# A change to a kernel

A Trainium2 kernel in Tile for eight cores. Each change is traced through the code before it is run; then its result is given, and at the end why.

## The inputs

From the reference program:

~~~python
kernel_name = 'mk_decoder_postln_d1_seqx_r8_4095b5'
~~~

The reference program's inputs, by name, type and shape, before any split over the cores:

~~~text
x: bfloat16 [64, 128, 128]
ctx_1024: bfloat16 [64, 120, 128]
L0_attn_Wq: bfloat16 [128, 128]
L0_attn_bq: bfloat16 [128]
L0_attn_Wk: bfloat16 [128, 128]
L0_attn_bk: bfloat16 [128]
L0_attn_Wv: bfloat16 [128, 128]
L0_attn_bv: bfloat16 [128]
L0_attn_Wo: bfloat16 [128, 128]
L0_attn_bo: bfloat16 [128]
L0_xattn_ln_m_g: bfloat16 [128]
L0_xattn_ln_m_b: bfloat16 [128]
L0_xattn_ln_l_g: bfloat16 [128]
L0_xattn_ln_l_b: bfloat16 [128]
L0_xattn_Wq: bfloat16 [128, 1024]
L0_xattn_Wkv: bfloat16 [128, 2048]
L0_xattn_Wout: bfloat16 [1024, 128]
L0_ffn_gate_w: bfloat16 [8, 128]
L0_ffn_w_gate: bfloat16 [8, 128, 176]
L0_ffn_w_up: bfloat16 [8, 128, 176]
L0_ffn_w_down: bfloat16 [8, 176, 128]
L0_ffn_sw_gate: bfloat16 [128, 352]
L0_ffn_sw_up: bfloat16 [128, 352]
L0_ffn_sw_down: bfloat16 [352, 128]
~~~

## The kernel

This version passes the check below. Parts that the changes do not touch are left out, as marked.

~~~python
from concourse import mybir
NB = 8
NP = NB // 2
H = 16
EPS = 1e-5
FP = mybir.dt.float32
BF = mybir.dt.bfloat16
HF = mybir.dt.float16
I32 = mybir.dt.int32
ACTF = mybir.ActivationFunctionType
ALU = mybir.AluOpType
AX = mybir.AxisListType
DEN_LO = 1e-30
DEN_HI = 1e20
def input_shard_spec():
    c = ("core_a", "core_b", "hbm")
    return {"x": (c, None, None), "ctx_1024": (c, None, None)}
def kernel(tc, ins, outs):
    nc = tc.nc
    out = outs[0]
    with (
        tc.sbuf_pool(name="w", bufs=1) as W,
# ... lines 23 to 25 left out
    ):
        PE, ACT, DVE, POOL = "PE", "ACT", "DVE", "POOL"
        clock = {PE: 0.0, ACT: 0.0, DVE: 0.0, POOL: 0.0}
        tokens = {"S": [0.0] * 2, "mm": [0.0] * 2, "av": [0.0] * 2, "pT": [0.0] * 3, "o": [0.0] * 2, "sg": [0.0] * 5}
        done = {}
        tasks = []
        state = {"cur": None, "chain": True}
        LAT = 190.0
        WINDOW = 120.0
        class Task:
            def __init__(self, gen, prio, at):
                self.gen, self.prio, self.ready, self.eng, self.block, self.end = gen, prio, at, None, None, at
        def width(ap):
            n = 1
            for d in ap.shape[1:]:
                n *= d
            return n
        def cost(eng, name, k):
            if eng == PE:
                n = width(k["rhs"]) if "rhs" in k else 128
                c = max(16.0, 0.515 * n)
                return c / 3.0 if "rhs" in k and k["lhsT"].shape[0] == 32 else c
            if "out" not in k:
                return 77.0
            n = width(k["out"])
            ins_ = [v for v in k.values() if hasattr(v, "shape") and hasattr(v, "dtype")]
            wide = any(v.dtype in (FP, I32) and width(v) > 8 for v in ins_)
            if eng == ACT:
                return 52.0 + 0.833 * n + (40.0 if name == "activation" else 0.0)
            if eng == DVE:
                if name == "reciprocal":
                    return 66.0 + 6.2 * n
                if name == "bn_stats":
                    return 202.0
                return 66.0 + (1.04 if wide else 0.52) * n
            if name == "tensor_scalar":
                return 150.0 + 4.8 * n
# ... lines 63 to 66 left out
            def __init__(self, eng, real):
                self.eng, self.real = eng, real
            def __getattr__(self, name):
                fn = getattr(self.real, name)
                def call(*args, **k):
                    r = fn(*args, **k)
                    book(self.eng, cost(self.eng, name, k))
                    return r
                return call
        def book(eng, c):
            t = state["cur"]
            base = t.ready if t is not None else 0.0
            start = max(clock[eng], base)
            clock[eng] = start + c
            if t is not None and state["chain"]:
                t.end = max(t.end, start + c)
        T, V, A, G = (Recorder(e, r) for e, r in ((PE, nc.tensor), (DVE, nc.vector), (ACT, nc.scalar), (POOL, nc.gpsimd)))
        def pick(n, wide=True):
            t = state["cur"]
            ready = t.end + LAT
            ends = {ACT: max(clock[ACT], ready) + 52.0 + 0.833 * n, DVE: max(clock[DVE], ready) + 66.0 + (1.04 if wide else 0.52) * n}
            return min(ends, key=ends.get)
        def copy(eng, out, in_):
            (A.copy if eng == ACT else V.tensor_copy)(out=out, in_=in_)
        def spawn(gen, prio, at=0.0):
            tasks.append(Task(gen, prio, at))
        def drive(stop=None):
            while tasks and (stop is None or stop not in done):
                best = None
                for t in tasks:
                    start = t.ready
                    if t.block is not None:
                        if t.block[0] == "tok":
                            if not tokens[t.block[1]]:
                                continue
                            start = max(start, tokens[t.block[1]][0])
                        else:
                            if any(k not in done for k in t.block[1]):
                                continue
                            start = max([start] + [done[k] for k in t.block[1]])
                    if t.eng is not None:
                        start = max(start, clock[t.eng])
                    t.start = start
                cand = [t for t in tasks if t.block is None or (tokens[t.block[1]] if t.block[0] == "tok" else all(k in done for k in t.block[1]))]
                assert cand, [(t.block, t.prio) for t in tasks]
                first = min(t.start for t in cand)
                best = min((t for t in cand if t.start <= first + WINDOW), key=lambda t: t.prio)
                if best.block is not None:
                    best.ready = max(best.ready, tokens[best.block[1]][0] if best.block[0] == "tok" else max(done[k] for k in best.block[1]))
                    best.block = None
                state["cur"] = best
                best.end = max(best.end, best.ready - LAT)
                y = next(best.gen, tasks)
                state["cur"] = None
                best.ready = max(best.ready, best.end + LAT)
                best.eng = None
                if y is tasks:
                    tasks.remove(best)
                elif isinstance(y, tuple):
                    best.block = y
                    best.eng = y[2] if len(y) > 2 else None
                else:
                    best.eng = y
        def grab(tag, name=None, dt=FP, eng=PE):
            yield ("tok", tag, eng)
            tokens[tag].pop(0)
            if name is None:
                return None
            return PS.tile([128, 1024 if tag == "S" or dt != FP else 512], dt, name=name, tag=tag)
        def give(tag):
            tokens[tag].append(state["cur"].end + LAT)
            tokens[tag].sort()
        def mark(key):
            done[key] = state["cur"].end + LAT
        def until(*keys):
            if any(k not in done for k in keys):
                yield ("key", keys)
            else:
                state["cur"].ready = max([state["cur"].ready] + [done[k] for k in keys])
        ident = W.tile([128, 128], BF, name="ident")
        identh = W.tile([128, 128], HF, name="identh")
# ... lines 148 to 151 left out
        warm = W.tile([128, 512], BF, name="warm")
        nc.vector.memset(warm[:], 0.0)
        x_sb = P.tile([128, NB, 128], BF, name="x_sb")
        wqkvo = W.tile([128, 4, 128], BF, name="wqkvo")
        bias_in = W.tile([128, 8], BF, name="bias_in")
        bo_row = W.tile([1, 128], BF, name="bo_row")
        ctx_sb = P.tile([128, NB, 128], BF, name="ctx_sb")
        xr = ins["x"][:].rearrange("b t d -> t b d")
        cr = ins["ctx_1024"][:].rearrange("b t d -> t b d")
        nc.scalar.preload_act_table(ACTF.Softplus)
        def load_bias(eng, i, n):
            eng.dma_start(out=bias_in[:, i:i + 1], in_=ins[n][:].rearrange("(p o) -> p o", o=1))
# ... lines 164 to 169 left out
        wq_n = W.tile([128, 1024], BF, name="wq_n")
        wkv_n = W.tile([128, 2048], BF, name="wkv_n")
# ... lines 172 to 178 left out
        wout = W.tile([128, 8, 128], BF, name="wout")
        nc.sync.dma_start(out=wout[:], in_=ins["L0_xattn_Wout"][:].rearrange("(k p) d -> p k d", p=128))
        gw_n = W.tile([8, 128], BF, name="gw_n")
        nc.sync.dma_start(out=gw_n[:], in_=ins["L0_ffn_gate_w"][:, :])
        wg = W.tile([128, 1760], BF, name="wg")
        wu = W.tile([128, 1760], BF, name="wu")
        wd = W.tile([128, 14, 128], BF, name="wd")
# ... lines 186 to 196 left out
        hm = W.tile([128, 16], FP, name="hm")
# ... lines 198 to 202 left out
        m4 = W.tile([128, 4], FP, name="m4")
        nc.vector.tensor_reduce(out=m4[:], in_=hm[:].rearrange("p (g j) -> p j g", j=4), axis=AX.X, op=ALU.add)
        m4b = W.tile([128, 4, 256], BF, name="m4b")
        nc.gpsimd.tensor_copy(out=m4b[:], in_=m4[:].unsqueeze(2).to_broadcast([128, 4, 256]))
        causal = W.tile([128, 128], BF, name="causal")
# ... lines 208 to 210 left out
        mask64 = W.tile([128, 64], BF, name="mask64")
        nc.vector.tensor_copy(out=mask64[0:64, :], in_=causal[0:64, 0:64])
        nc.vector.tensor_copy(out=mask64[64:128, :], in_=causal[64:128, 64:128])
        vs = P.tile([128, NB, H, 9], BF, name="vs")
# ... lines 215 to 220 left out
        ones_row = W.tile([1, 128], BF, name="ones_row")
        nc.vector.memset(ones_row[:], 1.0)
        ones_col = W.tile([128, 1], FP, name="ones_col")
        nc.vector.memset(ones_col[:], 1.0)
        nhalf = W.tile([128, 16], FP, name="nhalf")
        nc.vector.memset(nhalf[:], -0.5)
        eps1 = W.tile([128, 1], FP, name="eps1")
        nc.vector.memset(eps1[:], EPS)
        eps2 = W.tile([128, 1], FP, name="eps2")
        nc.vector.memset(eps2[:], EPS * EPS)
        esel = W.tile([8, 128], HF, name="esel")
# ... lines 232 to 236 left out
        def transpose(o, i, n=128):
            T.transpose(o, i, (identh if i.dtype == HF else ident)[0:n, 0:n])
        ordered = {mybir.EngineType.PE, mybir.EngineType.DVE, mybir.EngineType.Activation}
        region = tc.manual_schedule(engines=ordered)
        region.__enter__()
        warm_ps = PS.tile([128, 1024], FP, name="warm_ps", tag="S")
        for i in range(8):
            nc.tensor.matmul(warm_ps[:, (i % 2) * 512:(i % 2 + 1) * 512], lhsT=warm[:, 0:128], rhs=warm[:], start=True, stop=True)
        wT = W.tile([128, 4, 128], BF, name="wT")
        xT = P.tile([128, NB, 128], BF, name="xT")
        qsp = P.tile([128, NB * 128], BF, name="qsp")
        ksp = P.tile([128, NB * 128], BF, name="ksp")
        qexp = P.tile([128, NP, 4, 256], BF, name="qexp")
        ktok = P.tile([64, NB, 128], BF, name="ktok")
        def weight_transposes(i0, n):
            wT_ps = yield from grab("mm", "wT_ps", BF)
            for i in range(n):
                transpose(wT_ps[:, i * 128:(i + 1) * 128], wqkvo[:, i0 + i, :])
            yield DVE
            V.tensor_copy(out=wT[:, i0:i0 + n, :].rearrange("p a b -> p (a b)"), in_=wT_ps[:, 0:n * 128])
            give("mm")
            mark(("wT", i0))
        def x_transposes(p):
            xT_ps = yield from grab("av", "xT_ps", BF)
            for b in range(2):
                transpose(xT_ps[:, b * 128:(b + 1) * 128], x_sb[:, 2 * p + b, :])
            yield DVE
            V.tensor_copy(out=xT[:, 2 * p:2 * p + 2, :].rearrange("p b t -> p (b t)"), in_=xT_ps[:, 0:256])
            give("av")
        def project(p):
            xTp = xT[:, 2 * p:2 * p + 2, :].rearrange("p b t -> p (b t)")
            cols = slice(p * 256, (p + 1) * 256)
            pp = yield from grab("mm", "pp")
            for i in range(2):
                T.matmul(pp[:, i * 256:(i + 1) * 256], lhsT=wT[:, i, :], rhs=xTp, start=True, stop=True)
            for i, dst in ((0, qsp), (1, ksp)):
                yield ACT
                A.activation(out=dst[:, cols], in_=pp[:, i * 256:(i + 1) * 256], func=ACTF.Softplus, bias=bias_in[:, i:i + 1])
                if i == 0:
                    mark(("q", p))
            give("mm")
            mark(("proj", p))
        def expand(p):
            yield DVE
            V.tensor_tensor(out=qexp[:, p, :, :], in0=qsp[:, p * 256:(p + 1) * 256].unsqueeze(1).to_broadcast([128, 4, 256]), in1=m4b[:], op=ALU.mult)
            mark(("expand", p))
        def project_v(p):
            ps2 = slice(2 * p, 2 * p + 2)
            yield from until(("wT", 2))
            vp = yield from grab("mm", "vp")
            for b in range(2):
# ... lines 288 to 291 left out
            give("mm")
            yield from until(("proj", p))
            kt_ps = yield from grab("av", "kt_ps", BF)
            for b in range(2):
                transpose(kt_ps[0:64, b * 128:(b + 1) * 128], ksp[:, (2 * p + b) * 128:(2 * p + b) * 128 + 64])
            e = pick(256, False)
            yield e
            copy(e, ktok[:, ps2, :].rearrange("p b t -> p (b t)"), kt_ps[0:64, 0:256])
            give("av")
            mark(("vproj", p))
        def stat_tiles(name, n):
            return (R.tile([128, n, 6], FP, name=name + "_st", tag=name + "_st"),
                    R.tile([128, n, 2], FP, name=name + "_mv", tag=name + "_mv"))
        def stats(ys, st, mv, rows=128):
            yield DVE
            for b, y in enumerate(ys):
                V.bn_stats(out=st[0:rows, b, :], in_=y)
            yield DVE
            for b in range(len(ys)):
                V.bn_aggr(out=mv[0:rows, b, :], in_=st[0:rows, b, :])
        def rstd_act(mv, n, mul, add, name, rows=128):
            t = R.tile([128, n], FP, name=name + "_t", tag=name + "_t")
            r = R.tile([128, n], FP, name=name, tag=name)
            yield ACT
            A.activation(out=t[0:rows, :], in_=mv[0:rows, :, 1], func=ACTF.Ln, scale=mul, bias=add[0:rows, :])
            yield ACT
            A.activation(out=r[0:rows, :], in_=t[0:rows, :], func=ACTF.Exp, scale=-0.5)
            return r
        def rstd_pow(mv, n, name):
            t = R.tile([128, n], FP, name=name + "_t", tag=name + "_t")
            r = R.tile([128, n], FP, name=name, tag=name)
            yield POOL
            G.tensor_scalar(out=t[:], in0=mv[:, :, 1], scalar1=EPS, scalar2=None, op0=ALU.add)
            G.tensor_tensor(out=r[:], in0=t[:], in1=nhalf[:, 0:n], op=ALU.pow)
            return r
        def normalise(eng, o, y, mv, r, b, rows=128):
            eng.tensor_scalar(out=o, in0=y, scalar1=mv[0:rows, b, 0:1], scalar2=r[0:rows, b:b + 1], op0=ALU.subtract, op1=ALU.mult)
        kvT = P.tile([128, NB, 256], HF, name="kvT")
        nc.gpsimd.memset(kvT[:, :, 248:256], 0.0)
        x1 = P.tile([128, NB, 128], FP, name="x1")
        def scores(p, hh, pm):
            b0 = 2 * p
            s_ps = yield from grab("S", "s_ps")
            for r in range(2):
                rg = hh * 2 + r
                rows = slice(32 * rg, 32 * rg + 32)
                for b in range(2):
                    for c in range(2):
# ... lines 340 to 350 left out
        def self_attention(p):
            b0 = 2 * p
            pm = R.tile([128, 4, 2, 4, 64], BF, name="pm", tag="pm")
            yield from until(("expand", p), ("proj", p), ("xl", p - 1))
            for hh in range(2):
                spawn(scores(p, hh, pm), state["cur"].prio, state["cur"].ready)
            yield from until(("vproj", p))
            kv_ps = yield from grab("mm", "kv_ps")
            for b in range(2):
# ... lines 360 to 362 left out
            kvm = R.tile([128, 2, H, 9], BF, name="kvm", tag="kvm")
# ... lines 364 to 367 left out
            give("mm")
            yield from until(("pm", p, 0), ("pm", p, 1))
            o_ps = yield from grab("av", "o_ps")
            for b in range(2):
                t0 = (b0 + b) * 128
                T.matmul(o_ps[64:128, b * 144:(b + 1) * 144], lhsT=qsp[:, t0 + 64:t0 + 128],
                         rhs=kvm[:, b, :, :].rearrange("p h e -> p (h e)"), start=True, stop=False, tile_position=(0, 64), skip_group_check=True)
                for h in range(H):
                    for c in range(2):
                        rows = slice(64 * c, 64 * c + 64)
                        T.matmul(o_ps[rows, b * 144 + h * 9:b * 144 + (h + 1) * 9],
                                 lhsT=pm[rows, h // 4, b, h % 4, :], rhs=vs[rows, b0 + b, h, :],
# ... lines 380 to 382 left out
            rd = R.tile([128, 2 * H], FP, name="rd", tag="rd")
            V.reciprocal(out=rd[:], in_=ov[:, :, 8])
            yield DVE
            oa = R.tile([128, 2, 128], BF, name="oa", tag="oa")
# ... lines 387 to 392 left out
            oT = R.tile([128, 256], BF, name="oT", tag="oT")
            e = pick(256, False)
            yield e
            if e == ACT:
                A.activation(out=oT[:], in_=oT_ps[:, 0:256], func=ACTF.Identity, bias=bias_in[:, 2:3])
            else:
                V.tensor_scalar(out=oT[:], in0=oT_ps[:, 0:256], scalar1=bias_in[:, 2:3], scalar2=None, op0=ALU.add)
            give("mm")
            yield from until(("wT", 3))
            a_ps = yield from grab("av", "a_ps")
            for b in range(2):
                T.matmul(a_ps[:, b * 128:(b + 1) * 128], lhsT=ones_row[:], rhs=bo_row[:], start=True, stop=False)
                T.matmul(a_ps[:, b * 128:(b + 1) * 128], lhsT=oT[:, b * 128:(b + 1) * 128], rhs=wT[:, 3, :], start=False, stop=True)
            yield DVE
            y1 = R.tile([128, 2, 128], FP, name="y1", tag="y1")
            V.tensor_tensor(out=y1[:], in0=a_ps[:, 0:256].rearrange("p (b d) -> p b d", b=2), in1=x_sb[:, b0:b0 + 2, :], op=ALU.add)
            give("av")
            st, mv = stat_tiles("a", 2)
            yield from stats([y1[:, b, :] for b in range(2)], st, mv)
            yield from until("ln")
            r12 = yield from rstd_act(mv, 2, 1.0 + EPS, eps2, "r12")
            spawn(residual(b0, y1, mv), state["cur"].prio + 1, state["cur"].ready)
            yield DVE
            xl = R.tile([128, 2, 128], HF, name="xl", tag="xl")
            for b in range(2):
                normalise(V, xl[:, b, :], y1[:, b, :], mv, r12, b)
            mark(("xl", p))
            lT_ps = yield from grab("mm", "lT_ps", HF)
# ... lines 421 to 427 left out
            mark(("lat", p))
        def residual(b0, y1, mv):
            r1 = yield from rstd_act(mv, 2, 1.0, eps1, "r1")
            yield POOL
            for b in range(2):
                normalise(G, x1[:, b0 + b, :], y1[:, b, :], mv, r1, b)
            mark(("x1", b0 // 2))
        wqT = W.tile([128, 8, 128], BF, name="wqT")
        wkT = W.tile([128, 8, 128], BF, name="wkT")
        mqk = W.tile([128, H, 128], HF, name="mqk")
        def merge_transposes(dst, src, key):
            t_ps = yield from grab("mm", "t_ps", BF)
            for k in range(8):
                transpose(t_ps[:, k * 128:(k + 1) * 128], src[:, k * 128:(k + 1) * 128])
            e = pick(1024, False)
            yield e
            copy(e, dst[:].rearrange("p a b -> p (a b)"), t_ps[:])
            give("mm")
            mark(key)
        def merge(q, dst, key):
            yield from until("wqT", "wkT")
            m_ps = yield from grab("S", "m_ps")
            for k in range(4):
                for o in range(2):
                    rows = slice(64 * o, 64 * o + 64)
                    T.matmul(m_ps[:, o * 512 + k * 128: o * 512 + (k + 1) * 128],
                             lhsT=wqT[rows, q * 4 + k, :], rhs=wkT[rows, q * 4 + k, :], start=True, stop=True)
# ... lines 455 to 458 left out
            give("S")
            mark((key, q))
        cn = P.tile([128, NB, 128], HF, name="cn")
        cst = P.tile([128, NB, 6], FP, name="cst")
        cmv = P.tile([128, NB, 2], FP, name="cmv")
        def context(g, pool_from):
            bs = slice(4 * g, 4 * g + 4)
            for b in range(4):
                yield DVE
                V.bn_stats(out=cst[0:120, 4 * g + b, :], in_=ctx_sb[0:120, 4 * g + b, :])
            yield DVE
            for b in range(4):
                V.bn_aggr(out=cmv[0:120, 4 * g + b, :], in_=cst[0:120, 4 * g + b, :])
            yield from until("ln")
            crs = yield from rstd_act(cmv[:, bs, :], 4, 1.0, eps1, "crs", 120)
            for p in range(2):
                on_pool = 2 * p >= pool_from
                yield POOL if on_pool else DVE
                for b in range(2 * p, 2 * p + 2):
                    normalise(G if on_pool else V, cn[0:120, 4 * g + b, :], ctx_sb[0:120, 4 * g + b, :], cmv[:, bs, :], crs, b, 120)
                spawn(context_transpose(2 * g + p), state["cur"].prio, state["cur"].end + LAT)
        def context_transpose(p):
            cT_ps = yield from grab("av", "cT_ps", HF)
            for b in range(2):
                transpose(cT_ps[:, b * 128:b * 128 + 120], cn[0:120, p * 2 + b, :], 120)
            yield DVE
            V.tensor_scalar(
                out=kvT[:, p * 2:(p + 1) * 2, 128:248],
                in0=cT_ps[:, 0:256].rearrange("p (b t) -> p b t", b=2)[:, :, 0:120],
                scalar1=bias_in[:, 3:4], scalar2=bias_in[:, 4:5], op0=ALU.mult, op1=ALU.add)
            give("av")
            mark(("ctx", p))
        NV = 3
        vbs = [P.tile([128, 2, H, 65], BF, name=f"vb{i}") for i in range(NV)]
        for v in vbs:
            nc.gpsimd.memset(v[:, :, :, 64:65], 1.0)
        rden = P.tile([128, NB, H], FP, name="rden")
        x2b = P.tile([128, NB, 128], HF, name="x2b")
        x2T = P.tile([128, NB * 128], HF, name="x2T")
        v2 = P.tile([128, NB], FP, name="v2")
        gwT = W.tile([128, 8], BF, name="gwT")
        qps, obs, y2s = {}, {}, {}
        slow = []
        def q_unit(p, j, m, dt):
            if j == 0:
                qps[p] = R.tile([128, H, 2, 128], dt, name="qp", tag="qp")
            q_ps = yield from grab("mm", "q_ps")
            for i in range(2):
                T.matmul(q_ps[:, i * 256:(i + 1) * 256], lhsT=m[:, 2 * j + i, :], rhs=kvT[:, 2 * p:2 * p + 2, 0:128], start=True, stop=True)
            e = pick(512)
            yield e
            copy(e, qps[p][:, 2 * j:2 * j + 2, :, :].rearrange("p h b t -> p (h b t)"), q_ps[:])
            give("mm")
            mark(("qp", p, j))
        def v_unit(bb, k):
            hf, kt = k // 2, k % 2
            rows = 120 if kt else 128
            v_ps = yield from grab("mm", "v_ps")
            T.matmul(v_ps[0:rows, :], lhsT=kvT[:, bb, kt * 128:kt * 128 + rows],
                     rhs=wkv_n[:, 1024 + hf * 512: 1024 + (hf + 1) * 512], start=True, stop=True)
            e = pick(512)
            yield e
            copy(e, vbs[bb % NV][0:rows, kt, hf * 8:(hf + 1) * 8, 0:64], v_ps[0:rows, :].rearrange("p (h e) -> p h e", h=8))
            give("mm")
            mark(("v", bb, k))
# ... lines 524 to 540 left out
        def head_group(n):
            bb, hg = n // 4, n % 4
            p, b = bb // 2, bb % 2
            yield from until(("qp", p, 2 * hg + 1), ("qp", p, 2 * hg), ("ctx", p))
            if hg == 0:
                yield from grab("o", eng=None)
                obs[bb] = R.tile([128, H, 64], HF, name="o", tag="o")
                mark(("batch", bb))
            s_ps = yield from grab("S", "s2_ps")
            if n + 1 < 4 * NB:
                spawn(head_group(n + 1), state["cur"].prio, state["cur"].ready)
            for kt in range(2):
                T.matmul(s_ps[:, kt * 512:(kt + 1) * 512], lhsT=kvT[:, bb, kt * 128:(kt + 1) * 128],
# ... lines 554 to 557 left out
            pT = R.tile([128, 2, 4, 128], BF, name="pT", tag="pT", bufs=3)
            A.activation(out=pT[:].rearrange("p k h q -> p (k h q)"), in_=s_ps[:], func=ACTF.Exp, scale=0.125)
            give("S")
            yield from until(("v", bb, hg // 2 * 2), ("v", bb, hg // 2 * 2 + 1))
            yield from av_part(bb, hg, pT)
            if hg == 3:
                mark(("batch_end", bb))
                yield from finish(bb)
        def head_group_max(bb, hg):
            p, b = bb // 2, bb % 2
            if hg == 0:
                obs[bb] = R.tile([128, H, 64], BF, name="o_s", tag="o")
# ... lines 570 to 573 left out
            mx = R.tile([128, 4], FP, name="mx_s", tag="mx_s")
            V.tensor_reduce(out=mx[:], in_=sv[:, :, 0:248], axis=AX.X, op=ALU.max)
            V.tensor_scalar(out=mx[:], in0=mx[:], scalar1=-0.125, scalar2=None, op0=ALU.mult)
            pr = R.tile([128, 4, 256], BF, name="pr_s", tag="pr_s")
            pt_ps = yield from grab("mm", "pt_ps", BF)
            ptv = pt_ps[:].rearrange("p (k h q) -> p k h q", k=2, h=4)
            for h in range(4):
                A.activation(out=pr[:, h, 0:248], in_=sv[:, h, 0:248], func=ACTF.Exp, scale=0.125, bias=mx[:, h:h + 1])
                for kt, rows in ((0, 128), (1, 120)):
                    transpose(ptv[0:rows, kt, h, :], pr[:, h, kt * 128:kt * 128 + rows])
            yield from grab("pT")
            pT = R.tile([128, 2, 4, 128], BF, name="pT_s", tag="pT", bufs=3)
# ... lines 586 to 590 left out
        def finish(bb):
# ... lines 592 to 596 left out
            for k in range(8):
                transpose(oT2_ps[:, k * 128:(k + 1) * 128], of[:, k * 128:(k + 1) * 128])
            if not slow:
                give("o")
            oT2 = R.tile([128, 8, 128], dt, name="oT2", tag="oT2")
            e = pick(1024, False)
            yield e
            copy(e, oT2[:].rearrange("p k q -> p (k q)"), oT2_ps[:])
            give("av")
            w_ps = yield from grab("av", "w_ps")
            for k in range(8):
                T.matmul(w_ps[:, 0:128], lhsT=oT2[:, k, :], rhs=wout[:, k, :], start=(k == 0), stop=(k == 7))
            yield from until(("x1", p))
            yield DVE
            if b == 0:
                y2s[p] = (R.tile([128, 2, 128], FP, name="y2", tag="y2"),) + stat_tiles("b", 2)
            y2, st, mv = y2s[p]
            V.tensor_tensor(out=y2[:, b, :], in0=w_ps[:, 0:128], in1=x1[:, bb, :], op=ALU.add)
            give("av")
            yield DVE
            V.bn_stats(out=st[:, b, :], in_=y2[:, b, :])
            yield DVE
            V.bn_aggr(out=mv[:, b, :], in_=st[:, b, :])
            if b == 0:
                return
            last = p == NP - 1 and not slow
            if last:
                r2 = yield from rstd_pow(mv, 2, "r2p")
            else:
                r2 = yield from rstd_act(mv, 2, 1.0, eps1, "r2")
            nc.gpsimd.tensor_copy(out=v2[:, 2 * p:2 * p + 2], in_=r2[:])
            yield DVE
            for b in range(2):
                normalise(V, x2b[:, 2 * p + b, :], y2[:, b, :], mv, r2, b)
            x2T_ps = yield from grab("av", "x2T_ps", HF)
            for b in range(2):
                transpose(x2T_ps[:, b * 128:(b + 1) * 128], x2b[:, 2 * p + b, :])
            e = pick(256, False)
            yield e
            copy(e, x2T[:, p * 256:(p + 1) * 256], x2T_ps[:, 0:256])
            give("av")
            mark(("x2T", p))
        cbs = [P.tile([128, 512], BF, name=f"cb{g}") for g in range(2)]
        def router(g):
            yield from until(("x2T", 2 * g), ("x2T", 2 * g + 1), "silu")
            l_ps = yield from grab("mm", "l_ps")
            for b in range(4):
                T.matmul(l_ps[:, b * 8:(b + 1) * 8], lhsT=x2T[:, (g * 4 + b) * 128:(g * 4 + b + 1) * 128], rhs=gwT[:], start=True, stop=True)
            yield DVE
            lg = R.tile([128, 4, 8], FP, name="lg", tag="lg")
            V.tensor_copy(out=lg[:], in_=l_ps[:, 0:32].rearrange("p (b e) -> p b e", b=4))
            give("mm")
            yield DVE
            t8 = R.tile([128, 4, 8], FP, name="t8", tag="t8")
            for b in range(4):
                V.max(out=t8[:, b, :], in_=lg[:, b, :])
            yield DVE
            sm = R.tile([128, 4], FP, name="sm", tag="sm")
            V.tensor_tensor(out=sm[:], in0=t8[:, :, 0], in1=t8[:, :, 1], op=ALU.add)
            mk = R.tile([128, 4, 8], FP, name="mk", tag="mk")
            V.tensor_tensor(out=mk[:], in0=lg[:], in1=t8[:, :, 1:2].to_broadcast([128, 4, 8]), op=ALU.is_ge)
            df = R.tile([128, 4, 8], FP, name="df", tag="df")
            V.scalar_tensor_tensor(out=df[:], in0=lg[:], scalar=2.0, in1=sm[:].unsqueeze(2).to_broadcast([128, 4, 8]),
                                   op0=ALU.mult, op1=ALU.subtract)
            yield ACT
            A.activation(out=df[:], in_=df[:], func=ACTF.Tanh, scale=0.5)
            yield DVE
            cw = R.tile([128, 4, 8], HF, name="cw", tag="cw")
            V.scalar_tensor_tensor(out=cw[:], in0=df[:], scalar=1.0, in1=mk[:], op0=ALU.add, op1=ALU.mult)
            cT_ps2 = yield from grab("mm", "cT_ps2", HF)
            for b in range(4):
                transpose(cT_ps2[0:8, b * 128:(b + 1) * 128], cw[:, b, :])
            yield DVE
            cT = R.tile([8, 512], HF, name="cT", tag="cT")
            V.tensor_copy(out=cT[:], in_=cT_ps2[0:8, 0:512])
            give("mm")
            cb_ps = yield from grab("mm", "cb_ps")
            T.matmul(cb_ps[:], lhsT=esel[:], rhs=cT[:], start=True, stop=True)
            e = pick(512)
            yield e
            copy(e, cbs[g][:], cb_ps[:])
            give("mm")
            mark(("cb", g))
        outv = out[:].rearrange("b t d -> (b t d)").rearrange("(r q p f) -> q p r f", r=8, q=NP, p=128)
        pieces = [(128, 2), (96, 1)] + [(128, 2)] * 5 + [(128, 1)]
        blks = [0, 2, 3, 5, 7, 9, 11, 13]
        NPC = len(pieces)
        hTs = {}
        mines = [P.tile([128, 256], BF, name=f"mine{p}") for p in range(NP)]
        def wcol(w, blk, m):
            if blk < 3:
                return w[:, blk * 128: blk * 128 + m]
            return w[:, 352:1760].rearrange("d (p j) -> d j p", j=11)[:, blk - 3, :]
        fps = {}
        def ffn_piece(g, i, stop=7):
            cols = slice(g * 512, (g + 1) * 512)
            blk, (m, n) = blks[i], pieces[i]
            if i == 0:
                yield from until(("x2T", 2 * g), ("x2T", 2 * g + 1), "silu")
                if g not in hTs:
                    hTs[g] = R.tile([128, 14, 512], BF, name="hT", tag="hT")
            hT = hTs[g]
            yield from grab("sg", eng=None)
            sg = R.tile([128, 2, 512], BF, name="sg", tag="sg", bufs=5)
            g_ps = yield from grab("S", "g_ps")
            if i < stop:
                spawn(ffn_piece(g, i + 1, stop), state["cur"].prio + 1, state["cur"].ready)
            for k in range(n):
                T.matmul(g_ps[0:m, k * 512:(k + 1) * 512], lhsT=wcol(wg, blk + k, m), rhs=x2T[:, cols], start=True, stop=True)
            yield ACT
            A.activation(out=sg[0:m, 0:n, :].rearrange("p k t -> p (k t)"), in_=g_ps[0:m, 0:n * 512], func=ACTF.Silu)
            give("S")
            if g == 1:
                mark(("s", i))
            if blk >= 3:
                yield from until(("cb", g))
                e = POOL if i in (3, 5) else DVE
                yield e
                (G if e == POOL else V).tensor_tensor(out=sg[:, 0:n, :], in0=sg[:, 0:n, :], in1=cbs[g][:].unsqueeze(1).to_broadcast([128, n, 512]), op=ALU.mult)
            on_act = i in (2, 4, 6)
            ub = R.tile([128, 2, 512], BF, name="ub", tag="ub") if on_act else None
            for k in range(n):
                u_ps = yield from grab("av", "u_ps")
                T.matmul(u_ps[0:m, :], lhsT=wcol(wu, blk + k, m), rhs=x2T[:, cols], start=True, stop=True)
                if k == n - 1:
                    mark(("u", g, i))
                yield ACT if on_act else DVE
                if on_act:
                    A.copy(out=ub[0:m, k, :], in_=u_ps[0:m, :])
                else:
                    V.tensor_tensor(out=hT[0:m, blk + k, :], in0=u_ps[0:m, :], in1=sg[0:m, k, :], op=ALU.mult)
                give("av")
            if on_act:
                yield DVE
                V.tensor_tensor(out=hT[0:m, blk:blk + n, :], in0=ub[0:m, 0:n, :], in1=sg[0:m, 0:n, :], op=ALU.mult)
            give("sg")
            mark(("hT", g, i))
        def ffn_down(g):
            for i in range(NPC):
                blk, (m, n) = blks[i], pieces[i]
                yield from until(("hT", g, i))
                if i == 0:
                    fps[g] = yield from grab("mm", "f_ps")
                    T.matmul(fps[g][:], lhsT=warm[:, 0:128], rhs=warm[:], start=True, stop=False, skip_group_check=True)
                    for q in range(4):
                        tok = x2T[:, g * 512 + (q // 2) * 256:g * 512 + (q // 2 + 1) * 256].rearrange("d (t j) -> d j t", j=2)[:, q % 2, :]
                        T.matmul(fps[g][:, q * 128:(q + 1) * 128], lhsT=tok, rhs=identh[:], start=False, stop=False, skip_group_check=True)
                else:
                    yield PE
                hT = hTs[g]
                for k in range(blk, blk + n):
                    for q in range(4):
                        c0 = (q // 2) * 256
                        T.matmul(fps[g][:, q * 128:(q + 1) * 128], lhsT=hT[0:m, k, c0:c0 + 256].rearrange("f (t j) -> f j t", j=2)[:, q % 2, :],
                                 rhs=wd[0:m, k, :], start=False, stop=(i == NPC - 1), skip_group_check=True)
            mark(("down", g))
        def norm3(g, on_act):
            yield from until(("down", g))
            f = [fps[g][:, q * 128:(q + 1) * 128] for q in range(4)]
            st, mv = stat_tiles("f", 4)
            yield from stats(f, st, mv)
            if on_act:
                yield from until("ln2")
                r3 = yield from rstd_act(mv, 4, 1.0, eps1, "r3a")
            else:
                r3 = yield from rstd_pow(mv, 4, "r3")
            yield DVE
            nm = R.tile([128, 4], FP, name="nm", tag="nm")
            V.scalar_tensor_tensor(out=nm[:], in0=mv[:, :, 0], scalar=-1.0, in1=r3[:], op0=ALU.mult, op1=ALU.mult)
            for p in (2 * g, 2 * g + 1):
                q = 2 * (p - 2 * g)
                yield DVE
                normalise(V, mines[p][:, 0:128], f[q], mv, r3, q)
                yield ACT
                A.activation(out=mines[p][:, 128:256], in_=f[q + 1], func=ACTF.Identity, scale=r3[:, q + 1:q + 2], bias=nm[:, q + 1:q + 2])
                mark(("mine", p))
            give("mm")
        def gate_weights():
            gw_ps = yield from grab("mm", "gw_ps", BF)
            T.transpose(gw_ps[:, 0:8], gw_n[:], ident[0:8, 0:8])
            yield DVE
            V.tensor_copy(out=gwT[:], in_=gw_ps[:, 0:8])
            give("mm")
        def start_pair(p):
            yield from x_transposes(p)
            yield from until(("wT", 0))
            yield from project(p)
            spawn(project_v(p), state["cur"].prio, state["cur"].ready)
            yield from expand(p)
            yield from self_attention(p)
        def start_late(p):
            yield from x_transposes(p)
            yield from until(("wT", 0))
            yield from project(p)
        def load_table():
            yield from until(*[("proj", p) for p in range(NP)])
            yield ACT
            tc.keep_in_program_order(nc.scalar.preload_act_table_set("natural_log_exp_and_others"))
            book(ACT, 1283.0)
            mark("ln")
        def late_pair(p):
            yield from until(("lat", p - 1), ("pair", p - 2))
            spawn(project_v(p), state["cur"].prio, state["cur"].ready)
            yield from expand(p)
            yield from self_attention(p)
        def queries():
            for p in range(NP):
                yield from until(("lat", p), ("mqk", 0), ("mqk", 1), ("pair", p - 1), ("scored", p - 2))
                for j in range(8):
                    yield from q_unit(p, j, mqk, HF)
        def values():
            for bb in range(NB):
                yield from until(("lat", bb // 2), ("ctx", bb // 2), ("batch_end", bb - NV), ("batch", bb - 1))
                for k in range(4):
                    yield from v_unit(bb, k)
        def pairs():
            for p in range(NP):
                yield from until(("batch", 2 * p))
                mark(("pair", p))
        done.update({("pair", -1): 0.0, ("pair", -2): 0.0, ("scored", -1): 0.0, ("scored", -2): 0.0, ("batch", -1): 0.0, ("xl", -1): 0.0})
        done.update({("batch_end", -i): 0.0 for i in range(1, NV + 1)})
        spawn(weight_transposes(0, 2), 0, 3700.0)
        spawn(start_pair(0), 1, 3800.0)
# ... lines 820 to 840 left out
        okd = P.tile([128, NB * H], FP, name="okd")
        okv = P.tile([128, NB], FP, name="okv")
        rall = rden[:].rearrange("p b h -> p (b h)")
        def in_range(b0, b1):
            c = slice(b0 * H, b1 * H)
            ok1 = R.tile([128, NB * H], FP, name="ok1", tag="ok1")
            yield POOL
            G.tensor_scalar(out=ok1[:, c], in0=rall[:, c], scalar1=DEN_LO, scalar2=None, op0=ALU.is_ge)
            G.tensor_scalar(out=okd[:, c], in0=rall[:, c], scalar1=DEN_HI, scalar2=None, op0=ALU.is_le)
            G.tensor_tensor(out=okd[:, c], in0=okd[:, c], in1=ok1[:, c], op=ALU.mult)
            mark(("range", b1))
        def check():
            yield from until(("x2T", NP - 1), ("range", 6), ("range", NB))
            yield POOL
            G.tensor_scalar(out=okv[:], in0=v2[:], scalar1=1e-18, scalar2=None, op0=ALU.is_ge)
            G.tensor_tensor(out=okd[:, 0:NB], in0=okd[:, 0:NB], in1=okv[:], op=ALU.mult)
            yield DVE
            cnt = R.tile([128, 1], FP, name="cnt", tag="cnt")
            V.tensor_reduce(out=cnt[:], in_=okd[:], axis=AX.X, op=ALU.add)
            c_ps = yield from grab("mm", "c_ps")
            T.matmul(c_ps[0:1, 0:1], lhsT=cnt[:], rhs=ones_col[:], start=True, stop=True)
            yield DVE
            flag = R.tile([1, 1], I32, name="flag", tag="flag")
            V.tensor_copy(out=flag[:], in_=c_ps[0:1, 0:1])
            give("mm")
            flags.append(flag)
        def load_silu():
            yield ACT
            tc.keep_in_program_order(nc.scalar.preload_act_table(ACTF.Silu))
            book(ACT, 1283.0)
            mark("silu")
        def load_ln():
            yield from until(*[("s", i) for i in range(NPC)])
            yield ACT
            tc.keep_in_program_order(nc.scalar.preload_act_table_set("natural_log_exp_and_others"))
            book(ACT, 1283.0)
            mark("ln2")
        spawn(load_silu(), 0, clock[ACT])
        spawn(in_range(0, 6), 0, clock[POOL])
        spawn(in_range(6, NB), 0, clock[ACT])
        spawn(check(), 4)
        spawn(router(0), 2)
        spawn(router(1), 3)
        spawn(ffn_piece(0, 0), 40)
        spawn(ffn_down(0), 50)
        spawn(norm3(0, False), 70)
        spawn(ffn_piece(1, 0, 1), 60)
        drive()
        region.__exit__(None, None, None)
        n_ok = nc.values_load(flags[0][0:1, 0:1], min_val=0, max_val=128 * NB * H)
        with tc.If(n_ok < 128 * NB * H):
            slow.append(True)
            mb = R.tile([128, H, 128], BF, name="mb", tag="mb", bufs=1)
            def do(*gens):
                for gen in gens:
                    spawn(gen, 0)
                    drive()
            do(*[merge(q, mb, "mb") for q in range(2)])
            for p in range(NP):
                do(*[q_unit(p, j, mb, BF) for j in range(8)])
                for bb in (2 * p, 2 * p + 1):
                    do(*[v_unit(bb, k) for k in range(4)])
                    do(*[head_group_max(bb, hg) for hg in range(4)])
                    do(finish(bb))
            do(router(0), router(1))
            spawn(ffn_piece(0, 0), 0)
            spawn(ffn_down(0), 1)
            drive()
            do(norm3(0, False), ffn_piece(1, 0, 1))
        evs = [P.tile([128, 8, 256], BF, name=f"ev{p}") for p in range(NP)]
        with tc.manual_schedule(engines=ordered):
            with tc.collective(replica_groups=[list(range(8))], shared_outs=[ev[:] for ev in evs], sems=NP) as cc:
                def send(p):
                    yield from until(("mine", p))
                    cc.remote_dma_broadcast_einops(evs[p][:], mines[p][:], remote_sem=cc.sems[p], repeat="R p f -> S p R f")
                for p in range(NP):
                    spawn(send(p), 0)
                spawn(ffn_piece(1, 2), 2)
                spawn(ffn_down(1), 10)
                spawn(load_ln(), 0)
                spawn(norm3(1, True), 1)
                drive()
                for p in range(NP):
                    cc.wait_inc(cc.sems[p], 16, acquire=[evs[p][:]])
                    nc.sync.dma_start(out=outv[p], in_=evs[p][:])
~~~

## The check

Each version is built for the chip and then run in the instruction-level simulator with its race detector on. The run must end, and the outputs must be finite and agree with the reference within bounds. A version can fail by a data race, a semaphore race, a deadlock, NaN or inf, wrong values, a read of memory that it has not written, or a refusal by the build. The simulator fills memory that was never written with NaN and refuses most reads of bytes that still belong to an earlier tile. Tile gives a tile its slot at its first write; tiles of one tag take their slots in the order in which the code first writes them, while other ready work may be reordered; a deadlock over slots is found when the kernel is built.

## Change 1, to the kernel above

~~~diff
--- before.py
+++ after.py
@@ -701,32 +701,48 @@
             g_ps = yield from grab("S", "g_ps")
             if i < stop:
                 spawn(ffn_piece(g, i + 1, stop), state["cur"].prio + 1, state["cur"].ready)
+            on_act = i in (2, 4, 6)
+            e = None if blk < 3 else POOL if i in (3, 5) else DVE
+            for key in ("sg", "hT"):
+                done.pop((key, g, i), None)
+            spawn(ffn_up(g, i, sg, on_act), state["cur"].prio, state["cur"].ready)
             for k in range(n):
                 T.matmul(g_ps[0:m, k * 512:(k + 1) * 512], lhsT=wcol(wg, blk + k, m), rhs=x2T[:, cols], start=True, stop=True)
+            if on_act:
+                mark(("u", g, i))
             yield ACT
             A.activation(out=sg[0:m, 0:n, :].rearrange("p k t -> p (k t)"), in_=g_ps[0:m, 0:n * 512], func=ACTF.Silu)
             give("S")
             if g == 1:
                 mark(("s", i))
-            if blk >= 3:
+            if e != POOL:
+                mark(("u", g, i))
+            if e is not None:
                 yield from until(("cb", g))
-                e = POOL if i in (3, 5) else DVE
                 yield e
                 (G if e == POOL else V).tensor_tensor(out=sg[:, 0:n, :], in0=sg[:, 0:n, :], in1=cbs[g][:].unsqueeze(1).to_broadcast([128, n, 512]), op=ALU.mult)
-            on_act = i in (2, 4, 6)
+            if e == POOL:
+                mark(("u", g, i))
+            mark(("sg", g, i))
+        def ffn_up(g, i, sg, on_act):
+            cols = slice(g * 512, (g + 1) * 512)
+            blk, (m, n) = blks[i], pieces[i]
+            hT = hTs[g]
             ub = R.tile([128, 2, 512], BF, name="ub", tag="ub") if on_act else None
+            yield from until(("u", g, i))
             for k in range(n):
                 u_ps = yield from grab("av", "u_ps")
                 T.matmul(u_ps[0:m, :], lhsT=wcol(wu, blk + k, m), rhs=x2T[:, cols], start=True, stop=True)
-                if k == n - 1:
-                    mark(("u", g, i))
-                yield ACT if on_act else DVE
                 if on_act:
+                    yield ACT
                     A.copy(out=ub[0:m, k, :], in_=u_ps[0:m, :])
                 else:
+                    yield from until(("sg", g, i))
+                    yield DVE
                     V.tensor_tensor(out=hT[0:m, blk + k, :], in0=u_ps[0:m, :], in1=sg[0:m, k, :], op=ALU.mult)
                 give("av")
             if on_act:
+                yield from until(("sg", g, i))
                 yield DVE
                 V.tensor_tensor(out=hT[0:m, blk:blk + n, :], in0=ub[0:m, 0:n, :], in1=sg[0:m, 0:n, :], op=ALU.mult)
             give("sg")
@@ -750,11 +766,17 @@
                         T.matmul(fps[g][:, q * 128:(q + 1) * 128], lhsT=hT[0:m, k, c0:c0 + 256].rearrange("f (t j) -> f j t", j=2)[:, q % 2, :],
                                  rhs=wd[0:m, k, :], start=False, stop=(i == NPC - 1), skip_group_check=True)
             mark(("down", g))
-        def norm3(g, on_act):
+        n3 = {}
+        def stats3(g):
             yield from until(("down", g))
             f = [fps[g][:, q * 128:(q + 1) * 128] for q in range(4)]
             st, mv = stat_tiles("f", 4)
             yield from stats(f, st, mv)
+            n3[g] = f, mv
+            mark(("stats3", g))
+        def norm3(g, on_act):
+            yield from until(("stats3", g))
+            f, mv = n3[g]
             if on_act:
                 yield from until("ln2")
                 r3 = yield from rstd_act(mv, 4, 1.0, eps1, "r3a")
@@ -765,12 +787,17 @@
             V.scalar_tensor_tensor(out=nm[:], in0=mv[:, :, 0], scalar=-1.0, in1=r3[:], op0=ALU.mult, op1=ALU.mult)
             for p in (2 * g, 2 * g + 1):
                 q = 2 * (p - 2 * g)
+                spawn(norm3_act(p, q, f, r3, nm), state["cur"].prio, state["cur"].ready)
                 yield DVE
                 normalise(V, mines[p][:, 0:128], f[q], mv, r3, q)
-                yield ACT
-                A.activation(out=mines[p][:, 128:256], in_=f[q + 1], func=ACTF.Identity, scale=r3[:, q + 1:q + 2], bias=nm[:, q + 1:q + 2])
-                mark(("mine", p))
-            give("mm")
+                mark(("mineA", p))
+            yield from until(("mine", 2 * g), ("mine", 2 * g + 1))
+            give("mm")
+        def norm3_act(p, q, f, r3, nm):
+            yield ACT
+            A.activation(out=mines[p][:, 128:256], in_=f[q + 1], func=ACTF.Identity, scale=r3[:, q + 1:q + 2], bias=nm[:, q + 1:q + 2])
+            yield from until(("mineA", p))
+            mark(("mine", p))
         def gate_weights():
             gw_ps = yield from grab("mm", "gw_ps", BF)
             T.transpose(gw_ps[:, 0:8], gw_n[:], ident[0:8, 0:8])
@@ -883,7 +910,7 @@
         spawn(router(1), 3)
         spawn(ffn_piece(0, 0), 40)
         spawn(ffn_down(0), 50)
-        spawn(norm3(0, False), 70)
+        spawn(stats3(0), 70)
         spawn(ffn_piece(1, 0, 1), 60)
         drive()
         region.__exit__(None, None, None)
@@ -906,7 +933,7 @@
             spawn(ffn_piece(0, 0), 0)
             spawn(ffn_down(0), 1)
             drive()
-            do(norm3(0, False), ffn_piece(1, 0, 1))
+            do(stats3(0), ffn_piece(1, 0, 1))
         evs = [P.tile([128, 8, 256], BF, name=f"ev{p}") for p in range(NP)]
         with tc.manual_schedule(engines=ordered):
             with tc.collective(replica_groups=[list(range(8))], shared_outs=[ev[:] for ev in evs], sems=NP) as cc:
@@ -918,6 +945,8 @@
                 spawn(ffn_piece(1, 2), 2)
                 spawn(ffn_down(1), 10)
                 spawn(load_ln(), 0)
+                spawn(norm3(0, False), 20)
+                spawn(stats3(1), 1)
                 spawn(norm3(1, True), 1)
                 drive()
                 for p in range(NP):
~~~

### Trace

1. The hunks, in order.
 - `ffn_piece`: `on_act` and `e` are computed early, keys ("sg",g,i) and ("hT",g,i) are dropped from `done`, and `ffn_up` is spawned. The marks ("u",g,i) move, and ("sg",g,i) is new.
 - `ffn_up`: the up-projection becomes its own task. It uses tag "av" (PSUM), `ub`, `sg`, `hT`, and gives "sg".
 - `stats3(g)`: the statistics of `fps[g]` are split off; `n3[g] = f, mv` keeps PSUM slices and an R tile of tag "f_mv".
 - `norm3`: waits on ("stats3",g), reads `n3[g]`, and spawns `norm3_act`. It gives "mm" after both ("mine",p).
 - `norm3_act`: the ACT half of `mines[p]`.
 - First region: `norm3(0, False)` becomes `stats3(0)`.
 - If body: `do(norm3(0, False), ...)` becomes `do(stats3(0), ...)`.
 - Last region: `norm3(0, False)` and `stats3(1)` are spawned there.

2. `ffn_piece` against `ffn_up`, g=0, i=0: blk=0, m=128, n=2, so `e=None`. `hTs[0]` is set before the spawn, so `hT = hTs[g]` finds it. The new task waits on ("u",0,0), marked after the Silu because `e != POOL`. It grabs "av", issues its matmul, waits on ("sg",0,0), and multiplies. Silu's write of `sg` is traced before the multiply that reads it. The key ("sg",0,0) follows the Silu in generator order, so no read of `sg` precedes its write.

3. Middle trip i=3: blk=5, `e=POOL`. The Pool multiply is traced, then ("u",0,3) and ("sg",0,3) are marked. Trip i=2: blk=3, `on_act`; ("u",0,2) is marked after the g matmuls and again after Silu. `ub` is first written by `A.copy`, and the DVE multiply comes after ("sg",0,2). Last trip i=7: blk=13, n=1, `e=DVE`, and the block index 13 fits the 14 of `hT`.

4. Can `ffn_up` hold "av" while something it waits for needs "av"? For blk>=3 and `e=DVE` it may hold an "av" token until ("sg",0,i), which needs ("cb",0). `router(0)` takes only "mm" tokens, one at a time, and needs x2T, which `ffn_piece` at i=0 has already awaited. In the first region g=1 runs only i=0 and 1, with blk 0 and 2, and neither waits on cb. No cycle shows there. "sg" has 5 tokens; each is returned by `ffn_up`, which depends on no later piece's "sg".

5. `norm3` and `norm3_act`: DVE reads f[q] and ACT reads f[q+1] of one 512-column fp32 tile, which is one 2 KiB bank. The Trainium skill says that two engines on one bank and quadrant collide, so these must be ordered. Both reads go through the same tile and the dependency tracker orders same-bank pairs of two engines. ("mine",p) is marked only after ("mineA",p) and after the ACT write is traced, so `send(p)` follows both halves. `give("mm")` waits for both ("mine",p). This part closes.

6. "mm" tokens across the If. Initially 2. `ffn_down(0)` in the first region takes one and, with `norm3(0)` gone, nothing returns it there: 1 left. `check`, `router` and `gate_weights` take one and give it back. Inside the If, `q_unit` and `v_unit` do likewise; the return in `head_group_max` is left out. Then `ffn_down(0)` takes the second: 0 left. In the last region `ffn_down(1)` waits for "mm"; `norm3(0, False)` needs none, has ("stats3",0) done, and gives one. So the Python driver's `assert cand` is not tripped.

7. Which tiles does `norm3(0)` read? The body of `with tc.If(n_ok < 128 * NB * H)` is traced by Python in every build, taken or not at run time.
 - First region: `fps[0] = yield from grab("mm", "f_ps")` makes PSUM tile F1; `stats3(0)` makes `st, mv` as S1, M1 and sets `n3[0] = (slices of F1, M1)`.
 - If body: `ffn_down(0)` runs again. `fps[g]` is assigned unconditionally, unlike `hTs`, which is guarded by `if g not in hTs`, so `fps[0]` becomes F2. `do(stats3(0), ...)` makes M2 through `stat_tiles("f", 4)` and overwrites `n3[0] = (slices of F2, M2)`.
 - Last region: `f, mv = n3[g]` yields F2 and M2.

 So `norm3(0)`, which executes unconditionally, reads tiles whose only writers, the matmuls and `bn_aggr` of the If body, are conditional.

8. Did anything close this in the earlier version? There `norm3(0, False)` ran once in the first region on F1, M1 and once in the If on F2, M2. Both wrote `mines[0]` and `mines[1]`, tiles allocated once; only those crossed the If. `cbs`, `x2T` and `hTs[1]` cross in the same way, by one tile on both paths. F and M do not have that property after the change.

9. Is the If taken? `n_ok` counts `rden` values within [1e-30, 1e20] and `v2 >= 1e-18`; the body is the fallback with max subtraction. For ordinary drawn inputs all 128·8·16 = 16384 pass and the body is skipped. At run time F2 and M2 are then never written.

10. What is met there? The first access is `rstd_pow`: `G.tensor_scalar(out=t[:], in0=mv[:, :, 1], ...)` with mv = M2. R's default `bufs` is in the left-out lines 23 to 25. With two or more, M2 can sit in a slot of "f_mv" that no executed instruction has written. With one, or if the freed slot is reused, its bytes still belong to M1. Next, `normalise(V, mines[p][:, 0:128], f[q], ...)` reads F2. Its PSUM slot was last written by F1 or another "mm" tile, so the bytes belong to an earlier tile. The two slots could coincide with F1 and M1 and hold the right numbers, yet the ownership rule of the check still refuses a read of an earlier tile's bytes.

11. Remaining places. `stats3(1)` waits on ("down",1), marked only in the last region, so `norm3(1)` reads its own f and mv. The stale key ("stats3",0) only lets `norm3(0)` start. Stale ("u",0,i) keys in the If let up-matmuls be traced early, but reads of `sg` still wait on the dropped key.

12. Weighing: the token count and the split of `ffn_piece` hold. The fault is the overwritten `n3[0]`, present in every build and met whenever the If is skipped. An unwritten M2 slot might instead show as NaN, but a read of unwritten or foreign tile bytes is the event met first. The forecast is a refusal of that read.

Verdict before the run: it reads memory that it has not written, or goes out of bounds (chance of passing: 8 in 100).

### Result

The version read memory that it had not written, or went out of bounds.

~~~text
concourse.bass_interp.WorkerFailure: Worker process crashed during simulation: 1 (exit code 1), 2 (exit code 1), 3 (exit code 1), 4 (exit code 1), 5 (exit code 1), 6 (exit code 1), 7 (exit code 1), 8 (exit code 1)
Worker 1 raised RuntimeError: Attempt to read data for sbuf tensor f_mv_4071 (id: 389) accessed memory that's uninitialized
(The other workers' errors are in this exception's `raised`, and on stderr.)
~~~

## Trying a fix

Step 7 finds it: `f_mv_4071` is its M2, the second `f_mv` tile, written only in the skipped If and left in `n3[0]`. The number 389 is that tensor's id. F2 from `fps[0]` is the same slip, so both paths must share one statistics tile and one PSUM tile.

~~~diff
--- before.py
+++ after.py
@@ -753,5 +753,6 @@
                 yield from until(("hT", g, i))
                 if i == 0:
-                    fps[g] = yield from grab("mm", "f_ps")
+                    if g not in fps:
+                        fps[g] = yield from grab("mm", "f_ps")
                     T.matmul(fps[g][:], lhsT=warm[:, 0:128], rhs=warm[:], start=True, stop=False, skip_group_check=True)
                     for q in range(4):
@@ -768,8 +769,10 @@
             mark(("down", g))
         n3 = {}
+        mv3 = [P.tile([128, 4, 2], FP, name=f"mv3_{g}") for g in range(2)]
         def stats3(g):
             yield from until(("down", g))
             f = [fps[g][:, q * 128:(q + 1) * 128] for q in range(4)]
-            st, mv = stat_tiles("f", 4)
+            st = R.tile([128, 4, 6], FP, name="f_st", tag="f_st")
+            mv = mv3[g]
             yield from stats(f, st, mv)
             n3[g] = f, mv
@@ -931,7 +934,5 @@
                     do(finish(bb))
             do(router(0), router(1))
-            spawn(ffn_piece(0, 0), 0)
-            spawn(ffn_down(0), 1)
-            drive()
+            do(ffn_piece(0, 0), ffn_down(0))
             do(stats3(0), ffn_piece(1, 0, 1))
         evs = [P.tile([128, 8, 256], BF, name=f"ev{p}") for p in range(NP)]
~~~

Both paths now write the tiles that `norm3(0, False)` reads. One "mm" token stays out across the If and one remains for `ffn_down(1)`. The guard removes a yield, so `do` finishes the fallback's pieces before `ffn_down(0)` could use stale "hT" keys. Two small `mv3` tiles replace the `f_mv` slots. The main risk is a PSUM tile live across the If, or a new order in the last region; neither looks likely to fail. Chance of passing: 80 in 100.

The patched version passed the check.

The run confirms that the check's path reads written tiles; the patched version was not run on a chip. The patch cures the fault and keeps the split. The cause's "must share one statistics tile" is too strong: `stats3(0)` could instead run after the If. `do(ffn_piece(0, 0), ffn_down(0))` gives up the fallback's interleaved tracing, and the simulated run, which skipped the If, did not test it. Stale ("u", 0, i) keys remain there.

## Why change 1 failed

A tile read after a conditional has to be written on the path taken, and Python traces the arm in every build, whatever the run does. The rule comes from the code and the message. In the passing kernel each `norm3(0, False)` followed its own statistics on its own side of the If. A chip would likely be harmed too: by the code, it would normalise with whatever the slot held (not run).

The trace in hindsight. The forecast was right. Step 7 decided it, and step 10 named the first read.

One clause is loose: step 8's "only those crossed the If" holds only for the tiles that the two `norm3(0, False)` runs touched. Its own next sentence lists `cbs`, `x2T` and `hTs[1]` crossing too. Step 4 is too wide: of the pieces with `e=DVE`, those with `on_act` (i = 2, 4, 6) give "av" back before they wait on ("sg",0,i), so only i=7 can hold it that long; its conclusion stands.

Step 9 guessed from "ordinary drawn inputs" that the If is skipped; the uninitialised read bears this out. Step 10 left the slot open because the default `bufs` of R is unprinted; the message says uninitialized. The F2 read was not reached before the error; the patched version gives `f` one tile. Step 11 passes over the ("hT",0,i) keys left from the first region: each is dropped only when its piece gets past its "S" grab, so `ffn_down(0)` in the If could find one still set. The patched version traces all the pieces first.

To carry over. When a consumer moves past a runtime If, check that every Python dictionary entry it reads names a tile written on each path, the skipped one included, since an entry that the arm assigns is rebound in every build.
